# Start-up loads reordered and split across the SP and ACT queues, with the input prefetch run one chunk earlier

A Trainium2 kernel in raw Bass, reviewed for correctness before it was run.

## The reference

~~~python
import numpy as np
import jax
import jax.numpy as jnp
def _softmax(x, axis=-1):
    return jax.nn.softmax(x, axis=axis)
def _gelu(x):
    return jax.nn.gelu(x, approximate=True)
def _silu(x):
    return jax.nn.silu(x)
def _sigmoid(x):
    return jax.nn.sigmoid(x)
def _layernorm(x, axis=-1, eps=1e-05):
    m = jnp.mean(x, axis=axis, keepdims=True)
    v = jnp.var(x, axis=axis, keepdims=True)
    return (x - m) / jnp.sqrt(v + eps)
def _scatter_add(tgt, idx, src, axis=0):
    return tgt.at[idx].add(src)
def _segment_sum(src, seg, n):
    return jax.ops.segment_sum(src, seg, n)
kernel_name = 'mk_adaln_d1_jaxref_r4_b2df3d'
def setup_inputs(seed: int=0):
    np.random.seed(seed)
    _w = jnp.asarray
    def _L0_attn_setup():
        import jax, jax.numpy as jnp
        import numpy as np
        EMBED = 256
        HEADS = 16
        HEAD_DIM = EMBED // HEADS
        RANK = 8
        ALPHA = 16
        SCALE_LORA = ALPHA / RANK
        def _lora_linear(x, W, b, A, B):
            return x @ W.T + b + SCALE_LORA * (x @ A.T @ B.T)
        key = jax.random.key(seed)
        ks = jax.random.split(key, 17)
        d = {'x': jax.random.normal(ks[0], (2, 512, EMBED), dtype=jnp.float32)}
        names = ['q', 'k', 'v', 'o']
        i = 1
        for n in names:
            d[f'W{n}'] = jax.random.normal(ks[i], (EMBED, EMBED), dtype=jnp.float32) * 0.02
            i += 1
            d[f'b{n}'] = jnp.zeros((EMBED,), dtype=jnp.float32)
            d[f'A{n}'] = jax.random.normal(ks[i], (RANK, EMBED), dtype=jnp.float32) * 0.02
            i += 1
            d[f'B{n}'] = jax.random.normal(ks[i], (EMBED, RANK), dtype=jnp.float32) * 0.02
            i += 1
        return d
    _L0_attn_in = _L0_attn_setup()
    def _L0_ffn_setup():
        import jax, jax.numpy as jnp
        import numpy as np
        B, S, H, F, E = (1, 512, 256, 512, 8)
        def _swiglu(x, wg, wu, wd):
            return jax.nn.silu(x @ wg.T) * (x @ wu.T) @ wd.T
        key = jax.random.key(seed)
        ks = jax.random.split(key, 8)
        sc = 1.0 / np.sqrt(H)
        scf = 1.0 / np.sqrt(F)
        return {'hidden_states': jax.random.normal(ks[0], (B, S, H), jnp.float32), 'gate_w': jax.random.normal(ks[1], (E, H), jnp.float32) * sc, 'shared_gate': jax.random.normal(ks[2], (F, H), jnp.float32) * sc, 'shared_up': jax.random.normal(ks[3], (F, H), jnp.float32) * sc, 'shared_down': jax.random.normal(ks[4], (H, F), jnp.float32) * scf, 'r_gate': jax.random.normal(ks[5], (E, F, H), jnp.float32) * sc, 'r_up': jax.random.normal(ks[6], (E, F, H), jnp.float32) * sc, 'r_down': jax.random.normal(ks[7], (E, H, F), jnp.float32) * scf}
    _L0_ffn_in = _L0_ffn_setup()
    _L0_c = _w((lambda *s: np.random.randn(*s).astype(np.float32) * 0.05)(2, 256))
    _L0_wmod = _w((lambda *s: np.random.randn(*s).astype(np.float32) * 0.05)(256, 6 * 256) * 256 ** (-0.5))
    _d = {'L0_attn_x': _L0_attn_in['x'], 'L0_attn_Wq': _L0_attn_in['Wq'], 'L0_attn_bq': _L0_attn_in['bq'], 'L0_attn_Aq': _L0_attn_in['Aq'], 'L0_attn_Bq': _L0_attn_in['Bq'], 'L0_attn_Wk': _L0_attn_in['Wk'], 'L0_attn_bk': _L0_attn_in['bk'], 'L0_attn_Ak': _L0_attn_in['Ak'], 'L0_attn_Bk': _L0_attn_in['Bk'], 'L0_attn_Wv': _L0_attn_in['Wv'], 'L0_attn_bv': _L0_attn_in['bv'], 'L0_attn_Av': _L0_attn_in['Av'], 'L0_attn_Bv': _L0_attn_in['Bv'], 'L0_attn_Wo': _L0_attn_in['Wo'], 'L0_attn_bo': _L0_attn_in['bo'], 'L0_attn_Ao': _L0_attn_in['Ao'], 'L0_attn_Bo': _L0_attn_in['Bo'], 'L0_ffn_gate_w': _L0_ffn_in['gate_w'], 'L0_ffn_shared_gate': _L0_ffn_in['shared_gate'], 'L0_ffn_shared_up': _L0_ffn_in['shared_up'], 'L0_ffn_shared_down': _L0_ffn_in['shared_down'], 'L0_ffn_r_gate': _L0_ffn_in['r_gate'], 'L0_ffn_r_up': _L0_ffn_in['r_up'], 'L0_ffn_r_down': _L0_ffn_in['r_down'], 'L0_c': _L0_c, 'L0_wmod': _L0_wmod}
    _x0 = _d['L0_attn_x']
    _d['L0_attn_x'] = jax.random.normal(jax.random.fold_in(jax.random.key(seed), 1), (2, 2048, 256), dtype=_x0.dtype)
    del _x0
    return _d
def reference(L0_attn_x, L0_attn_Wq, L0_attn_bq, L0_attn_Aq, L0_attn_Bq, L0_attn_Wk, L0_attn_bk, L0_attn_Ak, L0_attn_Bk, L0_attn_Wv, L0_attn_bv, L0_attn_Av, L0_attn_Bv, L0_attn_Wo, L0_attn_bo, L0_attn_Ao, L0_attn_Bo, L0_ffn_gate_w, L0_ffn_shared_gate, L0_ffn_shared_up, L0_ffn_shared_down, L0_ffn_r_gate, L0_ffn_r_up, L0_ffn_r_down, L0_c, L0_wmod):
    def _L0_attn_ref(x, Wq, bq, Aq, Bq, Wk, bk, Ak, Bk, Wv, bv, Av, Bv, Wo, bo, Ao, Bo):
        import jax, jax.numpy as jnp
        import numpy as np
        EMBED = 256
        HEADS = 16
        HEAD_DIM = EMBED // HEADS
        RANK = 8
        ALPHA = 16
        SCALE_LORA = ALPHA / RANK
        def _lora_linear(x, W, b, A, B):
            return x @ W.T + b + SCALE_LORA * (x @ A.T @ B.T)
        N, S, _ = x.shape
        Q = _lora_linear(x, Wq, bq, Aq, Bq).reshape(N, S, HEADS, HEAD_DIM)
        K = _lora_linear(x, Wk, bk, Ak, Bk).reshape(N, S, HEADS, HEAD_DIM)
        V = _lora_linear(x, Wv, bv, Av, Bv).reshape(N, S, HEADS, HEAD_DIM)
        energy = jnp.einsum('nqhd,nkhd->nhqk', Q, K) / jnp.sqrt(jnp.float32(HEAD_DIM))
        attn = jax.nn.softmax(energy, axis=-1)
        out = jnp.einsum('nhqk,nkhd->nqhd', attn, V).reshape(N, S, EMBED)
        return _lora_linear(out, Wo, bo, Ao, Bo)
    def _L0_ffn_ref(hidden_states, gate_w, shared_gate, shared_up, shared_down, r_gate, r_up, r_down):
        import jax, jax.numpy as jnp
        import numpy as np
        B, S, H, F, E = (1, 512, 256, 512, 8)
        def _swiglu(x, wg, wu, wd):
            return jax.nn.silu(x @ wg.T) * (x @ wu.T) @ wd.T
        b, s, h = hidden_states.shape
        x = hidden_states.reshape(-1, h)
        shared_out = _swiglu(x, shared_gate, shared_up, shared_down)
        logits = x @ gate_w.T
        top_id = jnp.argmax(logits, axis=-1)
        score = jax.nn.sigmoid(jnp.max(logits, axis=-1))
        xs = x * score[:, None]
        def body(acc, ws):
            wg, wu, wd, e = ws
            xe = jnp.where((top_id == e)[:, None], xs, 0.0)
            return (acc + _swiglu(xe, wg, wu, wd), None)
        acc0 = jnp.zeros_like(x)
        routed_out, _ = jax.lax.scan(body, acc0, (r_gate, r_up, r_down, jnp.arange(E)))
        return (shared_out + routed_out).reshape(b, s, h)
    x = L0_attn_x
    mod = (_silu(L0_c) @ L0_wmod).reshape(L0_c.shape[0], 6, 1, -1)
    sa, ca, ga, sb, cb, gb = (mod[:, 0], mod[:, 1], mod[:, 2], mod[:, 3], mod[:, 4], mod[:, 5])
    ga = (2 * (ga >= 0) - 1) * jnp.maximum(jnp.abs(ga), 0.25)
    gb = (2 * (gb >= 0) - 1) * jnp.maximum(jnp.abs(gb), 0.25)
    h = _layernorm(x, axis=-1) * (1 + ca) + sa
    x = x + ga * _L0_attn_ref(h, L0_attn_Wq, L0_attn_bq, L0_attn_Aq, L0_attn_Bq, L0_attn_Wk, L0_attn_bk, L0_attn_Ak, L0_attn_Bk, L0_attn_Wv, L0_attn_bv, L0_attn_Av, L0_attn_Bv, L0_attn_Wo, L0_attn_bo, L0_attn_Ao, L0_attn_Bo)
    h = _layernorm(x, axis=-1) * (1 + cb) + sb
    x = x + gb * _L0_ffn_ref(h, L0_ffn_gate_w, L0_ffn_shared_gate, L0_ffn_shared_up, L0_ffn_shared_down, L0_ffn_r_gate, L0_ffn_r_up, L0_ffn_r_down)
    return x
_drawn_inputs = setup_inputs
def setup_inputs(seed=0):
    import zlib
    import numpy as np
    out = dict(_drawn_inputs(seed))
    spreads = {'L0_attn_bq': (0.0, 0.8),
     'L0_attn_bk': (0.0, 2.0),
     'L0_attn_bv': (0.0, 0.755),
     'L0_attn_bo': (0.0, 0.758)}
    factors = {'L0_attn_Wq': 8.0,
     'L0_attn_Aq': 8.0,
     'L0_attn_Bq': 8.0,
     'L0_attn_Wk': 8.0,
     'L0_attn_Ak': 8.0,
     'L0_attn_Bk': 8.0,
     'L0_attn_Wv': 8.0,
     'L0_attn_Av': 8.0,
     'L0_attn_Bv': 8.0,
     'L0_attn_Wo': 6.094,
     'L0_attn_Ao': 8.0,
     'L0_attn_Bo': 8.0}
    for name, (base, spread) in spreads.items():
        noise = np.random.default_rng([zlib.crc32(name.encode()), seed]).standard_normal(out[name].shape)
        drawn = base * np.exp(spread * noise) if base else spread * noise
        out[name] = jnp.asarray(drawn.astype(out[name].dtype))
    for name, factor in factors.items():
        out[name] = (out[name] * factor).astype(out[name].dtype)
    return out
~~~

## The kernel before

This version passed the check below.

Parts that the change does not touch are left out, as marked.

~~~python
from contextlib import ExitStack
import numpy as np
import concourse.bass as bass
from concourse import mybir
F32 = mybir.dt.float32
BF16 = mybir.dt.bfloat16
U32 = mybir.dt.uint32
ALU = mybir.AluOpType
ACT = mybir.ActivationFunctionType
AX = mybir.AxisListType
P = 128
B, S, D = 2, 2048, 256
H, DH = 16, 16
R = 8
LORA_SCALE = 2.0
F, E = 512, 8
T = B * S
HALF = D // P
FC = F // P
CH = 512
NCH = T // CH
CPB = S // CH
TPC = CH // P
NT = T // P
KT = S // P
NH = B * H
ROWS = 6 * DH
NTILE = NT + E - 1
NSLOT = NTILE * P
ZERO = 3
EPS = 1e-5
AHEAD = 2
Q_RUNS = ((0, 0, 3), (3, 0, 2), (5, 0, 1))
K_RUNS = ((0, 0, 3), (3, 1, 2), (5, 2, 1))
UNITS = KT * CPB
LEAD = 4 * CPB
UQ = 2 * D // P
TAGS = 4
XW = D + TAGS
MAXIMA = UNITS + 1
RING = 3
NSC = 4
NX = 4
NB = 3
# ... lines 45 to 70 left out
def block_kernel(nc, io, out):
    with ExitStack() as ctx:
        names = {}
        def sem(name):
            names[name] = ctx.enter_context(nc.semaphore(name))
            return names[name]
        ps = ctx.enter_context(nc.psum_tensor("ps", [P, 8, 512], F32))
        def scratch(name, shape, dt=F32):
            return nc.dram_tensor(name, shape, dt, kind="Internal").ap()
# ... lines 80 to 122 left out
        cB = r("cB", [P, HALF, B, P])
        wmod = r("wmod", [P, HALF, 6 * D])
        loA = r("loA", [R, 4, D])
        loB = r("loB", [R, 4, D])
        wT = r("wT", [P, 4, HALF, D])
        wqkv = r("wqkv", [P, 3, HALF, D])
        bqk = r("bqk", [P, 4])
# ... lines 130 to 133 left out
        gtmp = r("gtmp", [P, 3, B, 2, D])
        x_t = buffers("x_t", [P, TPC, D], F32, r)
        xn = buffers("xn", [P, TPC, D], F32, r)
        hT = buffers("hT", [P, HALF, CH], F32, r)
# ... lines 138 to 153 left out
        after_h2T = r.at
        o_in, l_in, x_in = [], [], []
        for u in range(2):
            o_in.append(r(f"o_in{u}", [P, HALF, CH]))
            l_in.append(r(f"l_in{u}", [P, HALF, CH]))
            x_in.append(r(f"x_in{u}", [P, TPC, D]))
        x1 = buffers("x1", [P, TPC, D], F32, r)
        h2 = buffers("h2", [P, TPC, D], F32, r)
        h2Tc = buffers("h2Tc", [P, HALF, CH], F32, r)
        stats2 = r("stats2", [P, TPC, 6])
        mv2 = r("mv2", [P, TPC, 2])
        std2 = r("std2", [P, TPC])
        r = Region(nc, after_h2T, late_at)
        sgate = buffers("sgate", [P, CH], F32, r)
        hid = buffers("hid", [P, FC, CH], F32, r)
        onehot = r("onehot", [P, NT, E])
        ra = r("ra", [P, NT, E])
        rb = r("rb", [P, NT, E])
        rt = r("rt", [P, NT, E])
        rmax = r("rmax", [P, NT])
        rix = r("rix", [P, NT])
        slot = r("slot", [P, NT], U32)
        cmp8 = r("cmp8", [P, E, NT])
        segs = r("segs", [P, 4, E])
        tcmp = r("tcmp", [P, 40, E])
        tile_f = r("tile_f", [P, 40])
        tile_e = r("tile_e", [P, 40], U32)
        sc_x = buffers("sc_x", [P, XW], F32, r, NSC)
        sc_ix = buffers("sc_ix", [P, 1], U32, r, NSC)
        ymod = r("ymod", [P, TPC, D])
        xr = buffers("xr", [P, TPC, D], F32, r)
        xs = buffers("xs", [P, XW], F32, r, NX)
        r = Region(nc, stage_at, experts_at)
        xsT = buffers("xsT", [P, HALF, P], F32, r)
        esig = buffers("esig", [P, F], F32, r)
        ehid = buffers("ehid", [P, F], F32, r)
        ehT = buffers("ehT", [P, FC, P], F32, r)
        eout = buffers("eout", [P, D], F32, r, NX)
        x2_in = buffers("x2_in", [P, D], F32, r, NX)
        cix = buffers("cix", [P, 1], U32, r, NX)
        gsel = buffers("gsel", [P, D], F32, r)
        assert r.at <= after_h2T
        block = ctx.enter_context(nc.Block())
        s_chain = {e: sem(f"chain_{e}") for e in ("dve", "act", "pool")}
        s_hold = sem("s_hold")
        s_eps = sem("s_eps")
        s_const = sem("s_const")
        s_wT = sem("s_wT")
        s_wmod = sem("s_wmod")
        s_late = sem("s_late")
        s_shared = sem("s_shared")
        s_csilu = sem("s_csilu")
        s_crow = sem("s_crow")
        s_lora = sem("s_lora")
        s_weff = sem("s_weff")
        s_mrow = sem("s_mrow")
        s_mcol = sem("s_mcol")
        s_colmod = sem("s_colmod")
        s_mod = sem("s_mod")
        s_gates = sem("s_gates")
        s_x = [sem(f"s_xload{u}") for u in range(2)]
        s_var = sem("s_var")
        s_std = sem("s_std")
        s_norm = sem("s_norm")
        s_xn_free = sem("s_xn_free")
        s_hT = sem("s_hT")
        s_unit = sem("s_unit")
        s_qbank_free = sem("s_qbank_free")
        s_rest = sem("s_rest")
        s_mid = sem("s_mid")
        s_qf_free = sem("s_qf_free")
        s_parts = [sem(f"s_parts{o}") for o in range(UQ)]
        s_v = sem("s_v")
        s_vbank_free = sem("s_vbank_free")
        s_stack = [sem(f"s_stack{p}") for p in range(NB)]
        s_rows = sem("s_rows")
        s_ones = sem("s_ones")
        s_vs = sem("s_vs")
        s_max = sem("s_max")
        s_ring = sem("s_ring")
        s_neg = sem("s_neg")
        s_mrows = [sem(f"s_mrows{p}") for p in range(NB)]
        s_score = sem("s_score")
        s_exp_free = sem("s_exp_free")
        s_prob_free = sem("s_prob_free")
        s_head = sem("s_head")
        s_hstore = sem("s_hstore")
        s_expert = sem("s_expert")
        s_zero = sem("s_zero")
        s_sums = sem("s_sums")
        s_rl = sem("s_rl")
        s_rlst = sem("s_rlst")
        s_oin = [sem(f"s_oin{u}") for u in range(2)]
        s_xin = [sem(f"s_xin{u}") for u in range(2)]
        s_on = sem("s_on")
# ... lines 249 to 273 left out
        s_x2 = sem("s_x2")
        s_x2st = [sem(f"s_x2st{u}") for u in range(2)]
        s_xsc = sem("s_xsc")
        s_xs = [sem(f"s_xs{u}") for u in range(NX)]
        s_xs_free = sem("s_xs_free")
        s_xsT = sem("s_xsT")
        s_egate = sem("s_egate")
        s_eup = sem("s_eup")
        s_esig = sem("s_esig")
        s_ehid = sem("s_ehid")
        s_ehTp = sem("s_ehTp")
        s_ehT = sem("s_ehT")
        s_ey = sem("s_ey")
        s_eout = sem("s_eout")
        s_sel = sem("s_sel")
        s_ix = sem("s_ix")
        s_x2in = [sem(f"s_x2in{u}") for u in range(NX)]
        s_out = sem("s_out")
        s_ost = [sem(f"s_ost{u}") for u in range(NX)]
        def hold(eng):
            eng.sem_inc(s_hold, 1)
        first_loads = [(loA, io["loA"]), (loB, io["loB"]), (cT, io["cT"]), (ident, io["ident"]),
                       (bqk_in, io["bqk"]), (bv_row, io["bv"].partition_broadcast(P))]
        late_loads = [(bo_row, io["bo"].partition_broadcast(P)), (gateT, io["gateT"]), (tags, io["tags"]),
                      (iotas, io["iotas"])]
        rows = lambda dram, t, n: dram[bass.ds(t * P, n * P), :].rearrange("(t p) d -> p t d", p=P)
        def root(act, g):
            act.wait_ge(s_var, g + 1)
            act.activation(std[:], mv[:, :, 1], ACT.Sqrt, bias=eps[:, 0:1]).then_inc(s_std, 1)
        def moments(dve, step, g, u, nth):
            dve.wait_ge(s_x[u], 16 * (nth + 1))
            for t in range(TPC):
                st = dve.bn_stats(stats[:, t, :], x_t[u][:, t, :])
            step(st)
            hold(dve)
            for t in range(TPC):
                a = dve.bn_aggr(mv[:, t, :], stats[:, t, :])
            a.then_inc(s_var, 1)
        def normalize(dve, step, g, u):
            dve.wait_ge(s_std, g + 1)
            step(dve.reciprocal(std[:], std[:]))
            wait(dve, s_xn_free, g - 1)
            for t in range(TPC):
                a = dve.tensor_scalar(xn[u][:, t, :], x_t[u][:, t, :], mv[:, t, 0:1], std[:, t:t + 1],
                                      ALU.subtract, ALU.mult)
            a.then_inc(s_norm, 1)
        def setup_sync(sp):
            for u in range(2):
                sp.dma_start(x_t[u][:], rows(io["x"], u * TPC, TPC)).then_inc(s_x[u], 16)
            for dst, src in first_loads:
                sp.dma_start(dst[:], src).then_inc(s_const, 16)
        def setup_scalar(act):
            act.dma_start(wT[:], io["wT"]).then_inc(s_wT, 16)
            act.dma_start(wmod[:], io["wmod"]).then_inc(s_wmod, 16)
            act.wait_ge(s_eps, 1)
            root(act, 0)
            act.wait_ge(s_const, 16 * len(first_loads))
            act.activation(cS[:], cT[:], ACT.Silu).then_inc(s_csilu, 1)
            root(act, 1)
        def setup_tensor(pe):
            pe.wait_ge(s_const, 16 * len(first_loads))
            for m in range(4):
                for k in range(HALF):
                    mm = pe.matmul(ps[:, 4 + m, k * D:(k + 1) * D], loA[:, m, k * P:(k + 1) * P], loB[:, m, :],
                                   start=True, stop=True)
            mm.then_inc(s_lora, 1)
            pe.wait_ge(s_wmod, 16)
            pe.wait_ge(s_csilu, 1)
            for v in range(2 * HALF):
                for k in range(HALF):
                    mm = pe.matmul(ps[:, 2, v * B:(v + 1) * B], wmod[:, k, v * P:(v + 1) * P], cS[:, k, :],
                                   start=(k == 0), stop=(k == 1))
            mm.then_inc(s_mcol, 1)
        def setup_vector(dve, step):
            step(dve.memset(eps[:], EPS))
            dve.memset(ones[:], 1.0)
            step(dve.memset(zero_row[:, 0:D], 0.0))
            dve.sem_inc(s_eps, 1)
            moments(dve, step, 0, 0, 0)
            normalize(dve, step, 0, 0)
            dve.wait_ge(s_const, 16 * len(first_loads))
            dve.tensor_scalar(bqk[:, 0:2], bqk_in[:, 0:2], 0.25, None, ALU.mult)
            dve.tensor_copy(bqk[:, 2:4], bqk_in[:, 2:4])
            dve.wait_ge(s_wT, 16)
            dve.wait_ge(s_lora, 1)
            for m in range(4):
                dst = wqkv[:, m] if m < 3 else woT[:]
                w = dve.scalar_tensor_tensor(dst.rearrange("p k d -> p (k d)"), ps[:, 4 + m, :], LORA_SCALE,
                                             wT[:, m].rearrange("p k d -> p (k d)"), ALU.mult, ALU.add)
            w.then_inc(s_weff, 1)
            dve.wait_ge(s_mcol, 1)
            step(dve.tensor_copy(colmod[:].rearrange("p v k b -> p (v k b)"), ps[:, 2, 0:2 * HALF * B]))
            dve.tensor_scalar(colmod[:, 1], colmod[:, 1], 1.0, None, ALU.add).then_inc(s_colmod, 1)
            moments(dve, step, 1, 1, 0)
            normalize(dve, step, 1, 1)
            dve.wait_ge(s_csilu, 1)
            dve.tensor_copy(cB[:], cS[:].unsqueeze(3).to_broadcast([P, HALF, B, P])).then_inc(s_crow, 1)
        def gates(pool, step):
            pool.wait_ge(s_mod, 4)
            step(pool.tensor_scalar(rowmod[:, :, 2, :], rowmod[:, :, 2, :], 1.0, None, ALU.add))
            for v in (0, 3):
                g, mag, sign = rowmod[:, :, v, :], gtmp[:, 0, :, v // 3, :], gtmp[:, 1, :, v // 3, :]
                step(pool.tensor_scalar(sign, g, 0.0, 2.0, ALU.is_ge, ALU.mult))
                step(pool.tensor_scalar(sign, sign, -1.0, None, ALU.add))
                step(pool.tensor_tensor(mag, sign, g, ALU.mult))
                step(pool.tensor_scalar(mag, mag, 0.25, None, ALU.max))
                step(pool.tensor_tensor(g, sign, mag, ALU.mult))
            pool.tensor_tensor(gbo[:], rowmod[:, :, 0, :], bo_row[:].unsqueeze(1).to_broadcast([P, B, D]),
                               ALU.mult).then_inc(s_gates, 1)
            pool.wait_ge(s_gates, 1)
        def project_sync(sp):
            def load(g, u):
                sp.dma_start(x_t[u][:], rows(io["x"], g * TPC, TPC)).then_inc(s_x[u], 16)
            def store(g, b, j):
                for o in range(UQ):
                    half = o % 2
                    sp.wait_ge(s_qf_free, UQ + UQ * g + o + 1)
                    dst = qk_dram[o // 2].rearrange("s (b c) t -> c s b t", b=B)
                    sp.dma_start(dst[half * P:(half + 1) * P, :, bass.ds(b, 1), bass.ds(j * CH, CH)].squeeze(2),
                                 parts[o][:]).then_inc(s_parts[o], 16)
            def following(g, u, b, j):
                sp.wait_ge(s_norm, g + 1)
                load(g + 2, u)
                store(g, b, j)
            with sp.Fori(0, CPB // 2) as i:
                for u in range(2):
                    following(2 * i + u, u, 0, 2 * i + u)
            for g in range(NCH - 2, NCH):
                sp.wait_ge(s_norm, g - 1)
                load(g, g % 2)
            for o in range(UQ):
                sp.wait_ge(s_parts[o], 16 * (CPB + 1))
            sp.wait_ge(s_rows, 1)
            stack(sp, (0, 0))
            store(CPB, 1, 0)
            stack(sp, (0, 1))
            for dst, src in late_loads:
                sp.dma_start(dst[:], src).then_inc(s_late, 16)
            store(CPB + 1, 1, 1)
            stack(sp, (0, 2))
            for dst, name in ((wgT, "wgT"), (wuT, "wuT"), (wdT, "wdT")):
                sp.dma_start(dst[:], io[name]).then_inc(s_shared, 16)
            for g in range(CPB + 2, NCH):
                store(g, 1, g % CPB)
        BESIDE = {CPB: 4, CPB + 1: 16, CPB + 2: 22, CPB + 3: UNITS - 42}
        def units_beside(g):
            if g not in BESIDE:
                return iter(()), [0] * 7
            first = sum(n for c, n in BESIDE.items() if c < g)
            n = BESIDE[g]
            share = [0, 0, 0, 0, 0, 0, n] if g == CPB else [n * (i + 1) // 7 - n * i // 7 for i in range(7)]
            return iter(range(first, first + n)), share
        def project_tensor(pe):
            pe.sem_inc(s_v, 1)
            pe.sem_inc(s_max, 1)
            def turn(g, u):
                pe.wait_ge(s_norm, g + 1)
                wait(pe, s_hT, g)
                for k in range(HALF):
                    for t in range(TPC):
                        mm = pe.transpose(ps[:, k, t * P:(t + 1) * P], xn[u][:, t, k * P:(k + 1) * P], ident[:])
                mm.then_inc(s_xn_free, 1)
            def qk(g, u, o):
                pe.wait_ge(s_qbank_free, UQ * g + o + 1)
                for k in range(HALF):
                    mm = pe.matmul(ps[:, 2 + o % 2, :], wqkv[:, o // 2, k, (o % 2) * P:(o % 2 + 1) * P],
                                   hT[u][:, k, :], start=(k == 0), stop=(k == 1))
                mm.then_inc(s_unit, 1)
            def v(g, u, half):
                pe.wait_ge(s_vbank_free, 2 * g + half + 1)
                for c in range(2):
                    t = 2 * half + c
                    for k in range(HALF):
                        mm = pe.matmul(ps[:, 7, c * D:(c + 1) * D], hT[u][:, k, t * P:(t + 1) * P],
                                       wqkv[:, 2, k, :], start=(k == 0), stop=(k == 1))
                mm.then_inc(s_v, 1)
            def chunk(g, u):
# ... lines 451 to 466 left out
                    chunk(2 * i + u, u)
            for g in range(CPB, NCH):
                chunk(g, g % 2)
        def project_scalar(act):
            act.sem_inc(s_qbank_free, AHEAD)
            for o in range(UQ):
                act.sem_inc(s_parts[o], 16)
            act.wait_ge(s_colmod, 1)
            def modulate(g, u, b):
                act.wait_ge(s_xn_free, g + 1)
                wait(act, s_v, 1 + 2 * (g - 1))
                for k in range(HALF):
                    a = act.activation(hT[u][:, k, :], ps[:, k, :], ACT.Identity,
                                       bias=colmod[:, 0, k, bass.ds(b, 1)], scale=colmod[:, 1, k, bass.ds(b, 1)])
                a.then_inc(s_hT, 1)
            def take(g, o):
                bank, scale = 2 + o % 2, 0.25 if o < 2 else 1.0
                act.wait_ge(s_unit, UQ * g + o + 1)
                act.wait_ge(s_qf_free, UQ * g + o + 1)
                act.activation(qf[o][:], ps[:, bank, :], ACT.Identity, bias=bqk[:, o:o + 1], scale=scale)
                act.wait_ge(s_parts[o], 16 * (g + 1))
                act.activation(parts[o][:, 0, :], ps[:, bank, :], ACT.Identity, bias=bqk[:, o:o + 1],
                               scale=scale).then_inc(s_qbank_free, 1)
            def middle(g, o):
                act.wait_ge(s_rest, UQ * g + o + 1)
                act.copy(parts[o][:, 1, :], rest[o][:]).then_inc(s_mid, 1)
            def chunk(g, u, b, more, more2):
                if more:
                    modulate(g + 1, 1 - u, b)
                take(g, 0)
                take(g, 1)
                middle(g, 0)
                if more2:
                    root(act, g + 2)
                take(g, 2)
                middle(g, 1)
                take(g, 3)
                middle(g, 2)
                middle(g, 3)
            modulate(0, 0, 0)
            with act.Fori(0, CPB // 2) as i:
                for u in range(2):
                    chunk(2 * i + u, u, (2 * i + u + 1) // CPB, True, True)
            for g in range(CPB, NCH):
                chunk(g, g % 2, 1, g + 1 < NCH, g + 2 < NCH)
        def project_vector(dve, step):
            dve.sem_inc(s_vbank_free, 1)
            dve.sem_inc(s_ring, 1)
            def v(g, half):
                dve.wait_ge(s_v, 2 * g + half + 2)
                dve.tensor_tensor(v_all[:, bass.ds(TPC * g + 2 * half, 2), :],
                                  ps[:, 7, :].rearrange("p (c d) -> p c d", d=D),
                                  bv_row[:].unsqueeze(1).to_broadcast([P, 2, D]), ALU.add).then_inc(s_vbank_free, 1)
            def chunk(g, u, nth, more2):
                units, share = units_beside(g if isinstance(g, int) else None)
                def beside(*steps):
                    for s in steps:
                        for _ in range(share[s]):
                            reduce_unit(dve, (0, 0), next(units))
                if more2:
                    moments(dve, step, g + 2, u, nth + 1)
                beside(0, 1, 2)
                v(g, 0)
                beside(3)
                if more2:
                    normalize(dve, step, g + 2, u)
                beside(4, 5)
                v(g, 1)
                beside(6)
            with dve.Fori(0, CPB // 2) as i:
                step.turns(i, 4)
                for u in range(2):
                    chunk(2 * i + u, u, i, True)
            step.close(CPB // 2, 4)
            for g in range(CPB, NCH):
                chunk(g, g % 2, g // 2, g + 2 < NCH)
        def project_gpsimd(pool, step):
            for p in range(NB):
                step(pool.memset(ks[p][ROWS:ROWS + 2, :], 1.0))
                step(pool.memset(vs[p][:], 0.0))
                step(pool.memset(vs[p][:, :, DH:DH + 1], 1.0))
            pool.sem_inc(s_rows, 1)
            pool.sem_inc(s_qf_free, UQ)
            def remainder(g, o):
                pool.wait_ge(s_qbank_free, AHEAD + UQ * g + o + 1)
                pool.tensor_tensor(rest[o][:], qf[o][:], parts[o][:, 0, :], ALU.subtract).then_inc(s_rest, 1)
            def last_part(g, o):
                pool.wait_ge(s_mid, UQ * g + o + 1)
                pool.tensor_tensor(parts[o][:, 2, :], rest[o][:], parts[o][:, 1, :],
                                   ALU.subtract).then_inc(s_qf_free, 1)
            with pool.Fori(0, NCH) as g:
                remainder(g, 0)
                remainder(g, 1)
                last_part(g, 0)
                remainder(g, 2)
# ... lines 562 to 575 left out
        def fetch_sums(sp, b):
            sp.wait_ge(s_hstore, 16 * (H * (b + 1) + 1))
            for dst, pairs, cols in sum_halves(b):
                sp.dma_start(dst, o_dram.rearrange("n (j r) t -> (n j) r t", r=32)[pairs, DH, cols]
                             ).then_inc(s_sums, 16)
        def store_inverse(sp, b):
            sp.wait_ge(s_rl, b + 1)
            for src, pairs, cols in sum_halves(b):
                sp.dma_start(rl_dram[pairs, cols], src).then_inc(s_rlst, 16)
        def invert(dve, b):
            mine = sums[:, b * CH // 2:(b + 1) * CH // 2]
            dve.wait_ge(s_sums, 32 * (b + 1))
            dve.reciprocal(mine, mine).then_inc(s_rl, 1)
        def stack(sp, h):
            p = buf(h)
            for which, runs, tile in ((0, Q_RUNS, qs[p]), (1, K_RUNS, ks[p])):
                for group, part, n in runs:
                    src = qk_dram[which]
                    if which == 0:
                        src = src[part:part + n]
                    else:
                        src = src[part:part + 1].to_broadcast([n, B * D, S])
                    sp.dma_start(tile[group * DH:(group + n) * DH, :],
                                 src[:, bass.ds(num(h) * DH, DH), :]).then_inc(s_stack[p], 16)
        def attend_sync(sp):
            for o in range(UQ):
# ... lines 602 to 638 left out
        TURNED_BANK = 4 + 1
# ... lines 640 to 651 left out
        def attend_tensor(pe):
# ... lines 653 to 656 left out
            def turn_maxima(h):
                pe.wait_ge(s_neg, num(h) + 1)
                pe.transpose(ps[0:KT, TURNED_BANK, 0:P], mneg[:, :], ident[:]).then_inc(s_max, 1)
            def scores(h, kt, half):
                p = buf(h)
                if kt == 0 and half == 0:
                    pe.wait_ge(s_mrows[p], 32 * (nth(h) + 2))
                pe.wait_ge(s_exp_free, 2 * KT * num(h) + 2 * kt + half + 1)
                for c in range(2):
                    q = (2 * half + c) * CH
                    mm = pe.matmul(ps[:, 2 * half + c, :], ks[p][0:ROWS + 2, kt * P:(kt + 1) * P],
                                   qs[p][0:ROWS + 2, q:q + CH], start=True, stop=True)
                mm.then_inc(s_score, 1)
            def weigh(h, kt):
                if kt == 0:
                    pe.wait_ge(s_vs, num(h) + 1)
                    pe.wait_ge(s_head, num(h))
                pe.wait_ge(s_exp_free, AHEAD + 2 * KT * num(h) + 2 * kt + 2)
                for j in range(CPB):
                    mm = pe.matmul(ps[32 * j:32 * j + 32, 7, :], vs[buf(h)][:, kt, :],
                                   prob[:, kt % 2, j * CH:(j + 1) * CH], start=(kt == 0), stop=(kt == KT - 1))
                mm.then_inc(s_prob_free, 1)
            def turn(h, after):
                for kt in range(1, KT + 1 if after else KT):
                    s = (h, kt) if kt < KT else (plus(h, 1), 0)
                    first, who = LEAD + CPB * (kt - 1), plus(h, 1)
                    turns = first == UNITS and after >= 1
                    if first >= UNITS:
                        first, who = first - UNITS, plus(h, 2)
                    units = [(who, first + c) for c in range(CPB)]
                    if after < (1 if who == plus(h, 1) else 2):
                        units = []
                    scores(*s, 0)
                    for k in units[:1]:
                        unit(*k)
                    scores(*s, 1)
                    if turns:
                        turn_maxima(plus(h, 1))
                    for k in units[1:2 if turns else 3]:
                        unit(*k)
                    weigh(h, kt - 1)
                    for k in units[2 if turns else 3:]:
                        unit(*k)
                if not after:
                    weigh(h, KT - 1)
            pe.wait_ge(s_rows, 1)
            pe.wait_ge(s_crow, 1)
            unit((0, 1), 0)
            turn_maxima((0, 0))
            for b in range(B):
                for c in range(2):
                    for k in range(HALF):
                        mm = pe.matmul(ps[:, 2 * b + c, :], cB[:, k, b, :],
                                       wmod[:, k, (c + 1) * 512:(c + 2) * 512], start=(k == 0), stop=(k == 1))
                    mm.then_inc(s_mrow, 1)
                    for k in range(4 * (2 * b + c), 4 * (2 * b + c + 1)):
                        if k:
                            unit((0, 1), k)
            pe.wait_ge(s_mod, 4)
            for half in range(2):
                scores((0, 0), 0, half)
            with pe.Fori(0, (NH - 2) // NB) as i:
                for u in range(NB):
                    turn((i, u), 2)
            turn((0, NH - 2), 1)
            turn((0, NH - 1), 0)
        def reduce_unit(dve, h, k):
            dve.wait_ge(s_max, 2 if first_head(h) and k == 0 else MAXIMA * num(h) + item(k) + 1)
            dve.tensor_reduce(mx[:, k // CPB, k % CPB:k % CPB + 1], ps[:, ring_bank(k), :], AX.X,
                              ALU.max).then_inc(s_ring, 1)
        def attend_vector(dve, step):
            unit = lambda h, k: reduce_unit(dve, h, k)
            def head(h, last=False, units=range(1, UNITS)):
                following = MAXIMA * (num(h) + 1)
                for k in units:
                    unit(h, k)
                dve.wait_ge(s_ring, following)
                dve.tensor_reduce(mneg[:], mx[:], AX.X, ALU.max, negate=True).then_inc(s_neg, 1)
                if not last:
                    dve.wait_ge(s_neg, num(h) + 1)
                    unit(plus(h, 1), 0)
                dve.wait_ge(s_max, following + (1 if last else 2))
                dve.wait_ge(s_mrows[buf(h)], 32 * (nth(h) + 1))
                turned = ps[0:KT, TURNED_BANK, 0:P]
                step(dve.tensor_copy(mb[buf(h)][:, 0, :], turned))
                dve.tensor_tensor(mb[buf(h)][:, 1, :], turned, mb[buf(h)][:, 0, :],
                                  ALU.subtract).then_inc(s_ring, 1)
            for p in range(NB):
                dve.sem_inc(s_mrows[p], 32)
            head((0, 0), units=())
            with dve.Fori(0, (NH - 2) // NB) as i:
                step.turns(i, NB)
                for u in range(NB):
                    head((i, 1 + u))
            step.close((NH - 2) // NB, NB)
# ... lines 752 to 781 left out
        def attend_gpsimd(pool, step):
            pool.wait_ge(s_late, 16 * len(late_loads))
            pool.tensor_copy(zero_row[:, D:XW], tags[:, NT, :]).then_inc(s_ones, 1)
            pool.wait_ge(s_ones, 1)
# ... lines 786 to 800 left out
            with pool.Fori(0, E) as i:
                for u in range(NB):
                    pool.wait_ge(s_prob_free, AHEAD + KT * (NB * i + u + 1))
                    stage((i, NB + u))
                    dst, name = ((rgT, "rgT"), (ruT, "ruT"), (rdT, "rdT"))[u]
                    pool.dma_start(dst[:, bass.ds(i, 1)], io[name][:, bass.ds(i, 1)]).then_inc(s_expert, 16)
                zero(i)
            for n in range(NB * (E + 1), NH):
# ... lines 809 to 819 left out
        def merge_load_x(sp, g, u):
            sp.dma_start(x_in[u][:], rows(io["x"], g * TPC, TPC)).then_inc(s_xin[u], 16)
        def merge_sync(sp):
            load = lambda *chunk: merge_load(sp, *chunk)
            def following(g, u, b, j):
                sp.wait_ge(s_op, g + 1)
                load(g + 2, u, b, j)
                sp.wait_ge(s_x1, g + 1)
                merge_load_x(sp, g + 2, u)
                store(g, u)
            def store(g, u):
                sp.wait_ge(s_x1, g + 1)
                sp.dma_start(rows(x1_dram, g * TPC, TPC), x1[u][:]).then_inc(s_x1st[u], 16)
            sp.wait_ge(s_head, NH)
            merge_load_x(sp, 1, 1)
            fetch_sums(sp, 1)
            sp.dma_start(before[:], io["before"]).then_inc(s_before, 16)
            following(0, 0, 0, 2)
            store_inverse(sp, 1)
            following(1, 1, 0, 3)
            sp.wait_ge(s_rlst, 64)
            with sp.Fori(1, NCH // 2 - 1) as i:
                for u in range(2):
                    following(2 * i + u, u, (i + 1) // 2, (i + 1) % 2 * 2 + u)
            store(NCH - 2, 0)
            store(NCH - 1, 1)
        GATE_BANK = (4, 2)
        def gate_up(pe, g, fc):
# ... lines 848 to 860 left out
        OUT_BANK = (0, 5)
        def merge_tensor(pe):
            pe.wait_ge(s_late, 16 * len(late_loads))
            pe.wait_ge(s_exp_free, AHEAD + 2 * KT * NH)
            pe.wait_ge(s_ring, MAXIMA * NH + 1)
# ... lines 866 to 984 left out
        def merge_scalar(act):
# ... lines 986 to 990 left out
            def take(g, u):
                act.wait_ge(s_h2, g + 1)
                act.dma_start(rows(h2_dram, g * TPC, TPC), h2[u][:]).then_inc(s_h2st[u], 16)
                act.wait_ge(s_h2_free, g + 1)
                for k in range(HALF):
# ... lines 996 to 1021 left out
        ROUTE_HIDDEN = 3
# ... lines 1023 to 1077 left out
        def shared_sync(sp):
            sp.wait_ge(s_route, 1)
            for u in range(2):
                sp.wait_ge(s_h2st[u], 16 * (NCH // 2 + 1))
                sp.wait_ge(s_x1st[u], 16 * (NCH // 2 + 1))
            def load(g, u):
                sp.dma_start(xr[u][:], rows(x1_dram, g * TPC, TPC)).then_inc(s_xr[u], 16)
            def token_rows(i, u):
                wait(sp, s_scat[u], 16 * i)
                sp.dma_start(sc_x[u][:, 0:D], h2_dram[bass.ds((NSC * i + u) * P, P), :]).then_inc(s_scx[u], 16)
            for u in range(NSC):
                token_rows(0, u)
            load(0, 0)
            load(1, 1)
            def store(g, u):
                sp.wait_ge(s_x2, g + 2)
                sp.dma_start(rows(x2_dram, g * TPC, TPC), xr[u][:]).then_inc(s_x2st[u], 16)
            with sp.Fori(0, NCH // 2 - 1) as i:
                for u in range(2):
                    for v in range(NSC):
                        token_rows(2 * i + u + 1, v)
                    store(2 * i + u, u)
                    sp.wait_ge(s_x2st[u], 16 * (i + 1))
                    load(2 * i + u + 2, u)
            for v in range(NSC):
                token_rows(NCH - 1, v)
            store(NCH - 2, 0)
            for u in range(NSC):
                sp.wait_ge(s_scat[u], 16 * (NT // NSC))
            for n in range(NX):
                routed_load(sp, (0, n))
            store(NCH - 1, 1)
        def scatter_gpsimd(pool, step):
            pool.wait_ge(s_route, 1)
# ... lines 1112 to 1384 left out
        def _(dve):
            step = Steps(dve, s_chain["dve"])
            setup_vector(dve, step)
            project_vector(dve, step)
            dve.wait_ge(s_late, 16 * len(late_loads))
            attend_vector(dve, step)
            merge_vector(dve, step)
# ... lines 1392 to 1402 left out
def laid_out(a):
# ... lines 1404 to 1411 left out
    return {
        "x": at("x").reshape(T, D),
        "cT": a["L0_c"].T.reshape(HALF, P, B).transpose(1, 0, 2),
        "wmod": a["L0_wmod"].reshape(HALF, P, 6 * D).transpose(1, 0, 2),
        "loA": np.stack([at("A" + n) for n in names], 1),
        "loB": np.stack([at("B" + n).T for n in names], 1),
        "wT": np.stack([by_rows(at("W" + n)) for n in names], 1),
        "bqk": np.concatenate([at("bq").reshape(HALF, P), at("bk").reshape(HALF, P)]).T,
        "bv": at("bv"),
# ... lines 1421 to 1431 left out
        "iotas": np.tile(np.concatenate([np.arange(E) - E, P * np.arange(NT), np.arange(40)]), (P, 1)).astype(np.float32),
    }
def kernel(**inputs):
    import concourse.bacc as bacc
    from concourse.bass_utils import run_bass_kernel_spmd
    nc = bacc.Bacc("TRN2", target_bir_lowering=False, num_devices=1)
    arrays, io = {}, {}
    for name, a in laid_out({k: np.asarray(v) for k, v in inputs.items()}).items():
        a = np.ascontiguousarray(a)
        arrays["in_" + name] = a
        io[name] = nc.dram_tensor("in_" + name, a.shape, mybir.dt.from_np(a.dtype), kind="ExternalInput").ap()
    out = nc.dram_tensor("out", (T + P, D), F32, kind="ExternalOutput").ap()
    block_kernel(nc, io, out)
    got = run_bass_kernel_spmd(nc, [arrays], core_ids=[0]).results[0]["out"]
    return got[:T].reshape(B, S, D)
~~~

## The change

The change shortens the time before the first normalized chunk. The first `x` tile goes at the head of the ACT queue, the small constants and `wT` go first on SP, and the `bv` broadcast gets its own semaphore so that nothing early waits for it. `wmod` is loaded in two pieces: columns 0 to 511, which the column modulation needs, go early on ACT, and the rest goes later on SP and is awaited only before the row modulation. Each `x` load in the projection loop is issued one chunk sooner.

~~~diff
--- before.py
+++ after.py
@@ -197,8 +197,9 @@
         s_chain = {e: sem(f"chain_{e}") for e in ("dve", "act", "pool")}
         s_hold = sem("s_hold")
         s_eps = sem("s_eps")
         s_const = sem("s_const")
+        s_bv = sem("s_bv")
         s_wT = sem("s_wT")
         s_wmod = sem("s_wmod")
         s_late = sem("s_late")
         s_shared = sem("s_shared")
@@ -317,22 +318,27 @@
                 a = dve.tensor_scalar(xn[u][:, t, :], x_t[u][:, t, :], mv[:, t, 0:1], std[:, t:t + 1],
                                       ALU.subtract, ALU.mult)
             a.then_inc(s_norm, 1)
         def setup_sync(sp):
-            for u in range(2):
-                sp.dma_start(x_t[u][:], rows(io["x"], u * TPC, TPC)).then_inc(s_x[u], 16)
-            for dst, src in first_loads:
+            for dst, src in first_loads[:-1]:
                 sp.dma_start(dst[:], src).then_inc(s_const, 16)
+            sp.dma_start(wT[:], io["wT"]).then_inc(s_wT, 16)
+            sp.dma_start(x_t[1][:], rows(io["x"], TPC, TPC)).then_inc(s_x[1], 16)
+            dst, src = first_loads[-1]
+            sp.dma_start(dst[:], src).then_inc(s_bv, 16)
+            sp.wait_ge(s_norm, 1)
+            sp.dma_start(x_t[0][:], rows(io["x"], 2 * TPC, TPC)).then_inc(s_x[0], 16)
+            sp.dma_start(wmod[:, :, 512:], io["wmod"][:, :, 512:]).then_inc(s_wmod, 16)
         def setup_scalar(act):
-            act.dma_start(wT[:], io["wT"]).then_inc(s_wT, 16)
-            act.dma_start(wmod[:], io["wmod"]).then_inc(s_wmod, 16)
+            act.dma_start(x_t[0][:], rows(io["x"], 0, TPC)).then_inc(s_x[0], 16)
+            act.dma_start(wmod[:, :, 0:512], io["wmod"][:, :, 0:512]).then_inc(s_wmod, 16)
             act.wait_ge(s_eps, 1)
             root(act, 0)
-            act.wait_ge(s_const, 16 * len(first_loads))
+            act.wait_ge(s_const, 16 * (len(first_loads) - 1))
             act.activation(cS[:], cT[:], ACT.Silu).then_inc(s_csilu, 1)
             root(act, 1)
         def setup_tensor(pe):
-            pe.wait_ge(s_const, 16 * len(first_loads))
+            pe.wait_ge(s_const, 16 * (len(first_loads) - 1))
             for m in range(4):
                 for k in range(HALF):
                     mm = pe.matmul(ps[:, 4 + m, k * D:(k + 1) * D], loA[:, m, k * P:(k + 1) * P], loB[:, m, :],
                                    start=True, stop=True)
@@ -350,9 +356,9 @@
             step(dve.memset(zero_row[:, 0:D], 0.0))
             dve.sem_inc(s_eps, 1)
             moments(dve, step, 0, 0, 0)
             normalize(dve, step, 0, 0)
-            dve.wait_ge(s_const, 16 * len(first_loads))
+            dve.wait_ge(s_const, 16 * (len(first_loads) - 1))
             dve.tensor_scalar(bqk[:, 0:2], bqk_in[:, 0:2], 0.25, None, ALU.mult)
             dve.tensor_copy(bqk[:, 2:4], bqk_in[:, 2:4])
             dve.wait_ge(s_wT, 16)
             dve.wait_ge(s_lora, 1)
@@ -390,18 +396,16 @@
                     sp.wait_ge(s_qf_free, UQ + UQ * g + o + 1)
                     dst = qk_dram[o // 2].rearrange("s (b c) t -> c s b t", b=B)
                     sp.dma_start(dst[half * P:(half + 1) * P, :, bass.ds(b, 1), bass.ds(j * CH, CH)].squeeze(2),
                                  parts[o][:]).then_inc(s_parts[o], 16)
-            def following(g, u, b, j):
-                sp.wait_ge(s_norm, g + 1)
-                load(g + 2, u)
-                store(g, b, j)
             with sp.Fori(0, CPB // 2) as i:
                 for u in range(2):
-                    following(2 * i + u, u, 0, 2 * i + u)
-            for g in range(NCH - 2, NCH):
-                sp.wait_ge(s_norm, g - 1)
-                load(g, g % 2)
+                    g = 2 * i + u
+                    sp.wait_ge(s_norm, g + 2)
+                    load(g + 3, 1 - u)
+                    store(g, 0, g)
+            sp.wait_ge(s_norm, NCH - 2)
+            load(NCH - 1, 1)
             for o in range(UQ):
                 sp.wait_ge(s_parts[o], 16 * (CPB + 1))
             sp.wait_ge(s_rows, 1)
             stack(sp, (0, 0))
@@ -510,8 +514,9 @@
             for g in range(CPB, NCH):
                 chunk(g, g % 2, 1, g + 1 < NCH, g + 2 < NCH)
         def project_vector(dve, step):
             dve.sem_inc(s_vbank_free, 1)
+            dve.wait_ge(s_bv, 16)
             dve.sem_inc(s_ring, 1)
             def v(g, half):
                 dve.wait_ge(s_v, 2 * g + half + 2)
                 dve.tensor_tensor(v_all[:, bass.ds(TPC * g + 2 * half, 2), :],
@@ -700,8 +705,9 @@
                 if not after:
                     weigh(h, KT - 1)
             pe.wait_ge(s_rows, 1)
             pe.wait_ge(s_crow, 1)
+            pe.wait_ge(s_wmod, 32)
             unit((0, 1), 0)
             turn_maxima((0, 0))
             for b in range(B):
                 for c in range(2):
~~~

## The check

The check is the build for the chip, then a run in the instruction-level simulator with its race detector on. The run must end, and the outputs must be finite and agree with the reference within bounds. The ways it can end:

A. it passes
B. a data race: two accesses to the same memory (SBUF, PSUM or DRAM) that nothing orders, a PSUM bank conflict among them
C. a semaphore race: a wait that different increments can meet, or an increment or clear that is not ordered with a wait and can change what the wait sees
D. deadlock or hang: instructions wait on each other for ever, whether the build finds the cycle, the simulator stops, or the run times out
E. NaN or inf turns up in an output or on the way
F. wrong values: finite, but they differ from the reference by more than the check allows
G. a read of memory that was never written or still holds another tile's data, or an access out of bounds
H. the build refuses the kernel: no space, an operand or instruction that the hardware rules do not allow, or a check of the builder such as low-precision accumulation
I. the chip stops the program with an error

## The review, before the run

**`s_wmod`, the highest risk.** The semaphore used to count one DMA and now counts two. ACT issues `wmod[:, :, 0:512]` and SP issues `wmod[:, :, 512:]`; each adds 16. `setup_tensor` still has `pe.wait_ge(s_wmod, 16)` and then reads `wmod[:, k, v * P:(v + 1) * P]` for `v` in 0..3, which is columns 0 to 511. That wait is meant to stand for the ACT piece alone.

SP issues its piece after `sp.wait_ge(s_norm, 1)`. That value follows `normalize(0)`, which needs `s_std` from `root(act, 0)` and `s_x[0]` from the `x_t[0]` load. ACT runs `root(act, 0)` after it has issued the first `wmod` DMA, but issue is not completion. The `x_t[0]` load is a different DMA, and its landing says nothing about `wmod`. No instruction on the path to `s_norm` waits on `s_wmod`.

In the other direction, PE's wait is not ordered before SP's issue either. PE waits for `s_const` and runs eight LoRA matmuls first, and `s_norm` depends on no PE work. So both DMAs can be in flight while PE waits for 16. The 16 can come from the SP piece, or from a mix of engine completions of both.

The Trainium skill's page "DMA: Bandwidth & Descriptors" describes this case: two DMAs in flight on one semaphore let a wait pass on the later one's increments. In likely timing the ACT piece lands first and the values come out right, but a race detector judges order rather than luck. The later `pe.wait_ge(s_wmod, 32)` takes the total, so it is sound for columns 512 to 1535.

**`s_const` and `s_bv`.** `first_loads[:-1]` is five DMAs, and the three visible waits ask for 80, the total. The last entry is `bv_row`, on `s_bv`. Its visible reader is `v` in `project_vector`, after `dve.wait_ge(s_bv, 16)`. Safe.

**`s_wT`.** One DMA, moved to SP, with one wait for 16. Safe.

**`x_t` and `s_x`.**
- Chunk 0 comes from ACT, and chunks 1 and 2 from `setup_sync`.
- Loop steps g = 0..3 load chunks 3, 4, 5, 6 into buffers 1, 0, 1, 0. Chunk 7 goes to buffer 1 after `s_norm >= 6`. Each chunk is loaded once, into buffer chunk % 2.
- Chunk g+3 overwrites chunk g+1, and `s_norm >= g + 2` says that chunk was normalized.
- Chunk 2 overwrites chunk 0 after `s_norm >= 1`.
- The ACT and SP increments of `s_x[0]` are ordered, because DVE has waited for the first 16 before `s_norm` reaches 1. This is the order that `s_wmod` lacks.

**Deadlock.**
- At step g SP now waits for `s_norm >= g + 2` before `store(g)`.
- That value needs ACT's `root(g + 1)`, inside ACT chunk g-1, whose takes need `s_parts >= 16 * g`. For g >= 2 those come from `store(g - 2)`, already issued; the seed covers earlier chunks.
- The `x` chunk it needs, g+1, was loaded at step g-2 or in setup.
- The final wait for 6 needs `root(5)` after takes of chunk 3, fed by `store(2)`. No cycle.
- In setup, SP issues all five constants, `wT`, `x_t[1]` and `bv` before it blocks on `s_norm`, and that first value needs only ACT and DVE.

**Shapes and bounds.** `wmod` is `[P, HALF, 1536]`. The two slices are disjoint, cover it, and match on both sides of each copy. `load(g + 3)` reaches chunk 6 at most inside the loop.

**Numerics and PSUM.** No arithmetic, bank or accumulation flag changes.

**Least trusted place:** `pe.wait_ge(s_wmod, 16)` in `setup_tensor`, now that a second, unordered DMA increments the same semaphore. A separate semaphore for the second piece would close it.

A 0.16, B 0.08, C 0.70, D 0.02, E 0.01, F 0.01, G 0.01, H 0.01, I 0.00

Forecast: C

## The result

The version failed with a semaphore race.

~~~text
SemaphoreRace: SP (I-202) increments semaphore 108:s_wmod from 16 to 32 and is not ordered after PE (I-960)'s wait for it >= 16, which can be met by Activation (I-4757) (incremented it to 16) and also by this update: on hardware the wait may pass after either.
~~~

## The repair

A later version passed the same check. Against the failing version:

~~~diff
--- before.py
+++ after.py
@@ -195,18 +195,19 @@
         assert r.at <= after_h2T
         block = ctx.enter_context(nc.Block())
         s_chain = {e: sem(f"chain_{e}") for e in ("dve", "act", "pool")}
         s_hold = sem("s_hold")
         s_eps = sem("s_eps")
         s_const = sem("s_const")
         s_bv = sem("s_bv")
         s_wT = sem("s_wT")
         s_wmod = sem("s_wmod")
+        s_wrow = sem("s_wrow")
         s_late = sem("s_late")
         s_shared = sem("s_shared")
         s_csilu = sem("s_csilu")
         s_crow = sem("s_crow")
         s_lora = sem("s_lora")
         s_weff = sem("s_weff")
         s_mrow = sem("s_mrow")
         s_mcol = sem("s_mcol")
         s_colmod = sem("s_colmod")
@@ -321,19 +322,19 @@
         def setup_sync(sp):
             for dst, src in first_loads[:-1]:
                 sp.dma_start(dst[:], src).then_inc(s_const, 16)
             sp.dma_start(wT[:], io["wT"]).then_inc(s_wT, 16)
             sp.dma_start(x_t[1][:], rows(io["x"], TPC, TPC)).then_inc(s_x[1], 16)
             dst, src = first_loads[-1]
             sp.dma_start(dst[:], src).then_inc(s_bv, 16)
             sp.wait_ge(s_norm, 1)
             sp.dma_start(x_t[0][:], rows(io["x"], 2 * TPC, TPC)).then_inc(s_x[0], 16)
-            sp.dma_start(wmod[:, :, 512:], io["wmod"][:, :, 512:]).then_inc(s_wmod, 16)
+            sp.dma_start(wmod[:, :, 512:], io["wmod"][:, :, 512:]).then_inc(s_wrow, 16)
         def setup_scalar(act):
             act.dma_start(x_t[0][:], rows(io["x"], 0, TPC)).then_inc(s_x[0], 16)
             act.dma_start(wmod[:, :, 0:512], io["wmod"][:, :, 0:512]).then_inc(s_wmod, 16)
             act.wait_ge(s_eps, 1)
             root(act, 0)
             act.wait_ge(s_const, 16 * (len(first_loads) - 1))
             act.activation(cS[:], cT[:], ACT.Silu).then_inc(s_csilu, 1)
             root(act, 1)
         def setup_tensor(pe):
@@ -700,19 +701,19 @@
                     for k in units[1:2 if turns else 3]:
                         unit(*k)
                     weigh(h, kt - 1)
                     for k in units[2 if turns else 3:]:
                         unit(*k)
                 if not after:
                     weigh(h, KT - 1)
             pe.wait_ge(s_rows, 1)
             pe.wait_ge(s_crow, 1)
-            pe.wait_ge(s_wmod, 32)
+            pe.wait_ge(s_wrow, 16)
             unit((0, 1), 0)
             turn_maxima((0, 0))
             for b in range(B):
                 for c in range(2):
                     for k in range(HALF):
                         mm = pe.matmul(ps[:, 2 * b + c, :], cB[:, k, b, :],
                                        wmod[:, k, (c + 1) * 512:(c + 2) * 512], start=(k == 0), stop=(k == 1))
                     mm.then_inc(s_mrow, 1)
                     for k in range(4 * (2 * b + c), 4 * (2 * b + c + 1)):
~~~

## Which parts matter

Each of these was run through the same check:

- only the part of the repair at lines 204 to 204 (from `s_late = sem("s_late")`) of the failing version: failed with a semaphore race, as before
- the repair without its part at lines 330 to 330 (from `sp.dma_start(wmod[:, :, 512:], io["wmod"][:, :, 512:]).then_inc(s_wmod`) of the failing version: failed with a semaphore race, as before
- the repair without its part at lines 709 to 709 (from `pe.wait_ge(s_wmod, 32)`) of the failing version: deadlocked ("DeadlockException: Deadlock detected! / simulate(): machine quiescent with 22 timeline(s) still parked — deadlock: /   core 0 I-1350: parked on SemWait { wait: SyncWait { sync_type: semaphore, id: 108, ant_name: Some("s_wmod"), wait_mode: sem_ge_imm, wait_value: Some(32), wait_reg: None }, receive_overhead_ns: 12 }")

## Why

The load of `wmod` used to be one DMA on ACT with one increment of 16. The change splits it into two DMAs on two queues, and both add 16 to the same semaphore:

- ACT, in `setup_scalar`: `act.dma_start(wmod[:, :, 0:512], io["wmod"][:, :, 0:512]).then_inc(s_wmod, 16)`
- SP, in `setup_sync`: `sp.dma_start(wmod[:, :, 512:], io["wmod"][:, :, 512:]).then_inc(s_wmod, 16)`

PE's `pe.wait_ge(s_wmod, 16)` in `setup_tensor` was left as it was. It guards the matmuls that read `wmod[:, k, v * P:(v + 1) * P]` for `v` from 0 to 3, which is columns 0 to 511. Its meaning is that ACT's piece has landed. With two sources of 16, either one can meet it.

For 16 to mean ACT's piece, SP's increment would have to come after that piece has landed; an order after PE's wait has passed gives this, and is the order that the tool finds missing. The only wait in `setup_sync`, standing before its last two DMAs, is `sp.wait_ge(s_norm, 1)`. That value comes from `normalize(dve, step, 0, 0)`, which needs `root(act, 0)` and the load of `x_t[0]`. Neither involves PE passing its wait or ACT's `wmod` DMA completing. ACT issues that DMA before `root(act, 0)`, but it does not wait for it to land.

So nothing orders SP's increment against PE's wait. In the simulated run ACT's update came first and took the semaphore to 16, and SP's took it "from 16 to 32". The tool objects that PE's wait for at least 16 "can be met by Activation (I-4757) (incremented it to 16) and also by this update". The only wait for 16 on `s_wmod` printed on PE is the one in `setup_tensor`.

The later `pe.wait_ge(s_wmod, 32)` is not the fault. It asks for the total of both DMAs, which only both together can supply.

The repair gives SP's piece its own semaphore. Three lines work together:

- `s_wrow = sem("s_wrow")` declares it. Run alone, it still fails with the race.
- SP's DMA becomes `.then_inc(s_wrow, 16)`. This is the line that removes the second increment. Without it the race returns.
- PE's later wait becomes `pe.wait_ge(s_wrow, 16)`. Without this line, ACT's 16 in `setup_scalar` is the only increment of `s_wmod` left. The wait for 32 in `attend_tensor` can then never be met, and the run reports a wait on `s_wmod` with `wait_value: Some(32)` as parked.

This is a cure, not a silencing. Each semaphore now counts one DMA, so 16 on it means that this DMA has landed whole. The row modulation reads `wmod[:, k, (c + 1) * 512:(c + 2) * 512]` for `c` of 0 and 1, which is columns 512 to 1535, exactly SP's piece.

The other edits of the change stay in the passing version: `s_bv`, the move of `wT` to SP, the reordered `x` loads and the earlier prefetch. They have nothing to do with this failure. `s_x[0]` also receives increments from both ACT and SP, but there DVE's wait for the first 16 precedes the `s_norm` value that SP waits for.

Holding SP's DMA back until PE had passed its wait, for example on `s_mcol`, should also order the two; this is not run. The evidence does not settle whether any value came out wrong in the failing run.

## On a chip

It could do harm. The Trainium skill's page "DMA: Bandwidth & Descriptors" states that a DMA's 16 arrives as separate increments and that two DMAs in flight on one semaphore can satisfy a wait before the first has fully landed, so PE could read unfinished columns of `wmod`, and the result that DVE copies into `colmod` would be wrong. How often that would happen with SP's piece issued only after `s_norm` reaches 1 is shown by nothing here.

## The review in hindsight

The forecast was right, and it named the wait, the two increments and the repair: "A separate semaphore for the second piece would close it."

The step that decided it was tracing what SP had waited for before its DMA and finding that "No instruction on the path to `s_norm` waits on `s_wmod`", then checking the other direction, that "`s_norm` depends on no PE work". That covers both ways in which the increment could have been ordered: after ACT's piece had landed, or after PE's wait had passed.

The comparison with `s_x[0]` was also useful. In setup it has the same shape, one increment from ACT and one from SP, and the review closed it by the DVE wait that lies between them.

The statement that in likely timing ACT's piece lands first fits the tool's message, where ACT took the semaphore to 16. The further remark that the values then come out right was not shown by any run.

## What to carry to other kernels

When one DMA is split into pieces that share its semaphore, recheck every wait on that semaphore that asks for less than the new total. A partial count stands for one piece only if no other piece can add to the semaphore before that piece has landed; check which wait enforces this, and that the other increment is ordered after that piece has landed or after the partial wait, the order that the race detector found missing here. Issuing the other piece later, on the same queue or another, is not such an order. Otherwise give each piece its own semaphore, and change the increment and its wait together: here the new increment without the new wait deadlocked, and the new wait without the new increment left the race in place.
